# A change to a kernel

A Trainium2 kernel in Tile. Each change is traced through the code before it is run; then its result is given, and at the end why.

## The kernel

This version passes the check below. Parts that the changes do not touch are left out, as marked.

~~~python
import math
from contextlib import ExitStack
import concourse.bass as bass
import concourse.tile as tile
from concourse import mybir
from concourse._compat import with_exitstack
from concourse.masks import make_identity
F32 = mybir.dt.float32
BF16 = mybir.dt.bfloat16
I32 = mybir.dt.int32
U8 = mybir.dt.uint8
AF = mybir.ActivationFunctionType
OP = mybir.AluOpType
PSUM = bass.MemoryType.PSUM
P = 128
NEG0 = -1e9
NEG1 = -1e30
EPS_HEAD = 1e-6
EPS = 1e-5
LOW = 1e-30
HIGH = 1e20
@with_exitstack
# ... lines 23 to 43 left out
):
    nc = tc.nc
    B, N, D = x.shape
    H0, _, HO = w0.shape
    T = a_src.shape[2]
    DFF = w1.shape[1]
    H1 = 8
    HD = D // H1
    NB = N // P
    DC = D // P
    FC = DFF // P
    HALF = 512
    NH = N // HALF
    BPH = HALF // P
    Q = 32
    TILE = 64
    PAIR = 2
    GB = 2
    QUAD = 4
    SCALE1 = 1.0 / math.sqrt(HD)
    assert H0 * HO == D and PAIR * HO == P and H0 * Q == P and DC * P == D and NB * P == N
    const = ctx.enter_context(tc.tile_pool(name="const", bufs=1))
    one = ctx.enter_context(tc.tile_pool(name="one", bufs=1))
    two = ctx.enter_context(tc.tile_pool(name="two", bufs=2))
    three = ctx.enter_context(tc.tile_pool(name="three", bufs=3))
    four = ctx.enter_context(tc.tile_pool(name="four", bufs=4))
    six = ctx.enter_context(tc.tile_pool(name="six", bufs=6))
    small = ctx.enter_context(tc.tile_pool(name="small", bufs=3))
    ps_s = ctx.enter_context(tc.tile_pool(name="ps_s", bufs=4, space=PSUM))
    ps_a = ctx.enter_context(tc.tile_pool(name="ps_a", bufs=2, space=PSUM))
    ps_o = ctx.enter_context(tc.tile_pool(name="ps_o", bufs=2, space=PSUM))
    ident = const.tile([P, P], F32, name="ident")
    make_identity(nc, ident)
    identb = const.tile([P, P], BF16, name="identb")
    nc.vector.tensor_copy(identb, ident)
    spread = const.tile([P, P], F32, name="spread")
# ... lines 80 to 82 left out
    unit = const.tile([P, H1 // QUAD, Q], F32, name="unit")
# ... lines 84 to 86 left out
    mhalf = const.tile([P, BPH * H0], F32, name="mhalf")
    nc.vector.memset(mhalf, -0.5)
    NR = NB * (H1 + 2 * H0)
    okr = const.tile([P, NR], F32, name="okr")
    nc.vector.memset(okr, 1.0)
    types = const.tile([P, B * NB], F32, name="types")
    w0e = const.tile([P, DC, D + H0], F32, name="w0e")
# ... lines 94 to 96 left out
    wsrc = const.tile([P, DC, P], F32, name="wsrc")
    nc.vector.memset(wsrc, 0.0)
    for src, dst in ((a_src, wsrc.rearrange("p c (h q) -> p c h q", q=Q)[:, :, :, 0]), (a_dst, w0e[:, :, D : D + H0])):
        a = one.tile([P, H0, HO, T], F32, name="v0")
        nc.scalar.dma_start(
            a.rearrange("p h e t -> p (h e t)"),
            bass.AP(tensor=src.tensor, offset=src.offset, ap=[[0, P], [1, H0 * HO * T]]),
        )
        for c in range(DC):
            t = two.tile([P, H0, HO], F32, name="z")
            nc.vector.tensor_mul(t, w0e[:, c, 0:D].rearrange("p (h e) -> p h e", e=HO), a[:, :, :, 0])
            nc.vector.tensor_reduce(dst[:, c, :], t, axis=mybir.AxisListType.X, op=OP.add)
    def rows(src, name):
        t = const.tile([P, D], F32, name=name)
        nc.scalar.dma_start(t, bass.AP(tensor=src.tensor, offset=src.offset, ap=[[0, P], [1, D]]))
        return t
    columns = []
    for name, src in (("g1_c", gamma1), ("be1_c", beta1), ("g2_c", gamma2), ("be2_c", beta2)):
        t = const.tile([P, DC], F32, name=name)
        nc.scalar.dma_start(t, src.rearrange("(c p) -> p c", p=P))
        columns.append(t)
    bias0_r = rows(bias0, "bias0_r")
    nbias0_r = rows(bias0, "nbias0_r")
    nc.vector.tensor_scalar(nbias0_r, nbias0_r, -1.0, None, op0=OP.mult)
    lng0_r = rows(lng0, "lng0_r")
    lnb0_r = rows(lnb0, "lnb0_r")
# ... lines 123 to 125 left out
    w1_sb = const.tile([P, DC, DFF], F32, name="w1_sb")
    nc.scalar.dma_start(w1_sb, w1.rearrange("(c p) f -> p c f", p=P))
    w2_sb = const.tile([P, FC, D], F32, name="w2_sb")
    nc.scalar.dma_start(w2_sb, w2.rearrange("(c p) d -> p c d", p=P))
    b1_sb = const.tile([P, FC], F32, name="b1_sb")
    nc.scalar.dma_start(b1_sb, b1.rearrange("c p -> p c"))
    g1_c, be1_c, g2_c, be2_c = columns
    pb = ps_o.tile([P, FC], F32, name="po")
    for f in range(FC):
        for c in range(DC):
            nc.tensor.matmul(
                pb[:, f : f + 1], w1_sb[:, c, f * P : (f + 1) * P], be2_c[:, c : c + 1], start=c == 0, stop=c == DC - 1
            )
    nc.vector.tensor_add(b1_sb, b1_sb, pb)
    for c in range(DC):
        nc.vector.tensor_scalar(w1_sb[:, c, :], w1_sb[:, c, :], g2_c[:, c : c + 1], None, op0=OP.mult)
    def power(src, n, name):
        r = small.tile([P, n], F32, name=name)
        nc.gpsimd.tensor_tensor(r, src, mhalf[:, :n], op=OP.pow)
        return r
    def statistics(src, mv):
        st = small.tile([P, 6], F32, name="st")
        nc.vector.bn_stats(st, src)
        nc.vector.bn_aggr(mv, st)
    def minus_mean(mean, r, n):
        t = small.tile([P, n], F32, name=f"t{n}")
        nc.vector.scalar_tensor_tensor(t, mean, -1.0, r, op0=OP.mult, op1=OP.mult)
        return t
    def scale_shift(dst, src, t, r, n):
        for g in range(n):
            nc.scalar.activation(dst[:, g, :], src[:, g, :], AF.Identity, bias=t[:, g : g + 1], scale=r[:, g : g + 1])
    def transpose_rows(dst, src, scale=None, shift=None):
        pt = ps_s.tile([P, DC, GB, P], F32, name="ps")
        for g in range(GB):
            for c in range(DC):
                nc.tensor.transpose(pt[:, c, g, :], src[:, g, c * P : (c + 1) * P], ident)
        pt = pt.rearrange("p c g q -> p c (g q)")
        if scale is None:
# ... lines 164 to 170 left out
    chains = []
    def begin(chain, wait):
        chains.append([clock[0] + wait, chain])
    def run(item):
        wait = next(item[1], None)
        if wait is None:
            chains.remove(item)
        else:
            item[0] = clock[0] + wait
    def advance(cost):
        clock[0] += cost
        for item in list(chains):
            if item[0] <= clock[0]:
                run(item)
    def complete(chain):
        for item in list(chains):
            if item[1] is chain:
                while item in chains:
                    run(item)
    def load_x(t, b, k, count):
        nc.sync.dma_start(t, x[b, k * P : (k + count) * P, :].rearrange("(g p) d -> p g d", p=P))
    adj_blocks = {}
    x_blocks = {}
    def load_adj(i):
        b, k = divmod(i, NB)
        if b < B:
            ak = adj_blocks[i] = three.tile([P, N], BF16, name="ak")
            nc.gpsimd.dma_start(ak, adj[b, k * P : (k + 1) * P, :])
    def load_blocks(i):
        b, k = divmod(i, NB // GB)
        if b < B:
            xk = x_blocks[i] = two.tile([P, GB, D], F32, name="xk")
            load_x(xk, b, k * GB, GB)
    def prepare(b, hb, esr, v0, dinv, mask):
        def turn_mask(k):
            i = b * NB + k
            ak = adj_blocks.pop(i)
            pt = ps_s.tile([P, NB, P], BF16, name="ps")
            for j in range(NB):
                nc.tensor.transpose(pt[:, j, :], ak[:, j * P : (j + 1) * P], identb)
            nc.scalar.copy(mask[k // BPH][:, :, k % BPH * P : (k % BPH + 1) * P], pt)
            nc.scalar.activation(ak, ak, AF.Square, bias=mhalf[:, 0:1], accum_out=types[:, i : i + 1])
            load_adj(i + 3)
        for k in range(0, NB, GB):
            i = b * (NB // GB) + k // GB
            load_blocks(i + 1)
            xk = x_blocks.pop(i)
            xT = one.tile([P, DC, GB * P], F32, name="xT")
            transpose_rows(xT, xk)
            yield 0.5
            turn_mask(k)
            yield 0.5
            es = ps_s.tile([P, GB * P], F32, name="ps")
            for c in range(DC):
                nc.tensor.matmul(es, wsrc[:, c, :], xT[:, c, :], start=c == 0, stop=c == DC - 1)
            nc.scalar.copy(esr[:, k * P : (k + GB) * P], es)
            if k % BPH == 0:
                hb.append(one.tile([P, BPH, D], F32, name=f"hb{k // BPH}"))
            phs = []
            for g in range(GB):
                ph = ps_s.tile([P, D + H0], F32, name="ps")
                for c in range(DC):
                    nc.tensor.matmul(ph, xT[:, c, g * P : (g + 1) * P], w0e[:, c, :], start=c == 0, stop=c == DC - 1)
                nc.scalar.activation(v0[:, k + g, :, HO], ph[:, D : D + H0], AF.Exp)
                nc.scalar.activation(dinv[:, k + g, :], ph[:, D : D + H0], AF.Exp, scale=-0.99)
                for hd in range(H0):
                    nc.scalar.mul(
                        v0[:, k + g, hd, 0:HO], ph[:, hd * HO : (hd + 1) * HO], v0[:, k + g, hd, HO : HO + 1]
                    )
                phs.append(ph)
            begin(take_h(hb[-1][:, k % BPH : k % BPH + GB, :], phs), 2.0)
            yield 2.6
            turn_mask(k + 1)
            yield 0.5
    def take_h(h, phs):
        for g in range(GB):
            nc.vector.tensor_add(h[:, g, :], phs[g][:, 0:D], bias0_r)
        yield from ()
    def attention0(b, hb, v0, esr, dinv, factors, mask, rinv, normed):
        groups = [(n, pair) for n in range(NH) for pair in range(H0 // PAIR)]
        steps = [(n, pair, j2) for n, pair in groups for j2 in range(0, NB, 2)]
        def spread_factor(n, pair):
            cb = two.tile([P, PAIR, HALF], F32, name="cb")
            pbs = [ps_s.tile([P, HALF], F32, name="ps") for _ in range(PAIR)]
            for e in range(PAIR):
                q = slice((pair * PAIR + e) * Q, (pair * PAIR + e + 1) * Q)
                nc.tensor.matmul(pbs[e], spread[q, :], esr[q, n * HALF : (n + 1) * HALF], start=True, stop=True)
            for e in range(PAIR):
                nc.scalar.activation(cb[:, e, :], pbs[e], AF.Exp, scale=0.99)
            return cb
        def weights(cb, n, pair, j2):
            ps = []
            for jb in (j2, j2 + 1):
                p = four.tile([P, PAIR, HALF], F32, name="p0")
                for e in range(PAIR):
                    hd = pair * PAIR + e
                    nc.vector.scalar_tensor_tensor(
                        p[:, e, :], cb[:, e, :], dinv[:, jb, hd : hd + 1], mask[n][:, jb, :], op0=OP.max, op1=OP.mult
                    )
                ps.append(p)
            return ps
        def products(ps, pair, j2, av):
            for i, p in enumerate(ps):
                for e in range(PAIR):
                    for q in range(BPH):
                        for at in range(0, P, TILE):
                            nc.tensor.matmul(
                                av[e][at : at + TILE, q, :],
                                p[:, e, q * P + at : q * P + at + TILE],
                                v0[:, j2 + i, pair * PAIR + e, :],
                                start=j2 + i == 0 and q == 0,
                                stop=j2 + i == NB - 1 and q == BPH - 1,
                            )
        cbs = {groups[0]: spread_factor(*groups[0])}
        yield 1.0
        nc.vector.tensor_copy(factors, v0[:, :, :, HO])
        ps = weights(cbs[groups[0]], *steps[0])
        yield 1.0
        for i, (n, pair, j2) in enumerate(steps):
            if j2 == 0:
                av = [ps_a.tile([P, BPH, HO + 1], F32, name="acc") for _ in range(PAIR)]
            products(ps, pair, j2, av)
            if i + 1 < len(steps):
                ps = weights(cbs[steps[i + 1][:2]], *steps[i + 1])
            if j2 == NB - 4 and i + 2 < len(steps):
                g = steps[i + 2][:2]
                cbs[g] = spread_factor(*g)
            yield 2.0
            if j2 == NB - 2:
                normed[n, pair] = after0(b, n, pair, av, hb[n], rinv[:, n * BPH : (n + 1) * BPH, :])
                begin(normed[n, pair], 0.0)
                yield 1.5
    def relu_residual(av, pair, hb, rinv):
        for e in range(PAIR):
            hd = pair * PAIR + e
            nc.vector.reciprocal(rinv[:, :, hd], av[e][:, :, HO])
            t = two.tile([P, BPH, HO], F32, name="relu")
            for q in range(BPH):
                nc.vector.scalar_tensor_tensor(
                    t[:, q, :],
                    av[e][:, q, 0:HO],
                    rinv[:, q, hd : hd + 1],
                    nbias0_r[:, hd * HO : (hd + 1) * HO],
                    op0=OP.mult,
                    op1=OP.max,
                )
            h = hb[:, :, hd * HO : (hd + 1) * HO]
            nc.vector.tensor_add(h, h, t)
    def after0(b, n, pair, av, o, rinv):
        relu_residual(av, pair, o, rinv)
        if pair < H0 // PAIR - 1:
            return
        yield 1.5
        heads = [P, BPH * H0, HO]
        rowwise = [P, BPH, D]
        xl = one.tile(rowwise, F32, name="xl")
        load_x(xl, b, n * BPH, BPH)
        oh = o.rearrange("p g (h e) -> p (g h) e", e=HO)
        s = small.tile([P, BPH * H0], F32, name="s0")
        nc.vector.tensor_reduce(s, oh, axis=mybir.AxisListType.X, op=OP.add)
        nc.vector.scalar_tensor_tensor(
            oh, s[:, :, None].to_broadcast(heads), -1.0 / HO, oh, op0=OP.mult, op1=OP.add
        )
        yield 2.0
        sq = one.tile(rowwise, F32, name="sq")
        nc.scalar.activation(sq, o, AF.Square)
        yield 2.5
        v = small.tile([P, BPH * H0], F32, name="v0s")
        nc.vector.tensor_reduce(v, sq.rearrange("p g (h e) -> p (g h) e", e=HO), axis=mybir.AxisListType.X, op=OP.add)
        nc.vector.tensor_scalar(v, v, 1.0 / HO, EPS_HEAD, op0=OP.mult, op1=OP.add)
        r = power(v, BPH * H0, "r0")
        nc.vector.tensor_mul(o, o, lng0_r[:, None, :].to_broadcast(rowwise))
        nc.vector.tensor_add(xl, xl, lnb0_r[:, None, :].to_broadcast(rowwise))
        yield 3.0
        nc.vector.tensor_mul(oh, oh, r[:, :, None].to_broadcast(heads))
        nc.vector.tensor_add(o, o, xl)
        yield 2.0
        mv = small.tile([P, BPH, 2], F32, name="mv0")
        for g in range(BPH):
            statistics(o[:, g, :], mv[:, g, :])
        v2 = small.tile([P, 2, BPH], F32, name="v2")
        nc.vector.tensor_scalar(v2[:, 0, :], mv[:, :, 1], 1.0 + EPS, EPS * EPS, op0=OP.mult, op1=OP.add)
        nc.vector.tensor_scalar(v2[:, 1, :], mv[:, :, 1], EPS, None, op0=OP.add)
        r2 = power(v2.rearrange("p i g -> p (i g)"), 2 * BPH, "r2")
        yield 4.0
        t = minus_mean(mv[:, :, 0], r2[:, 0:BPH], BPH)
        ratio = small.tile([P, BPH], F32, name="ratio")
        nc.vector.tensor_mul(ratio, v2[:, 0, :], r2[:, 0:BPH])
        nc.vector.tensor_mul(ratio, ratio, r2[:, BPH : 2 * BPH])
        yield 1.5
        v1 = three.tile(rowwise, F32, name="v1")
        scale_shift(v1, o, t, r2, BPH)
        yield 2.5
        x1 = three.tile(rowwise, F32, name="x1")
        for g in range(BPH):
            nc.vector.scalar_tensor_tensor(
                x1[:, g, :], v1[:, g, :], ratio[:, g : g + 1], be1_r, op0=OP.mult, op1=OP.add
            )
        nT = two.tile([P, DC, HALF], F32, name="nT")
        for g in range(0, BPH, GB):
            transpose_rows(nT[:, :, g * P : (g + GB) * P], v1[:, g : g + GB, :], g1_c, be1_c)
            yield 1.5
        handed[b, n] = x1, v1, nT
    def attention1(nT, v1, mask, done):
        steps = [(n, quad, jb) for n in range(NH) for quad in range(H1 // QUAD) for jb in range(NB)]
        def exponentials(n, quad, jb):
            keys = slice(jb % BPH * P, (jb % BPH + 1) * P)
            tiles = [ps_s.tile([P, HALF], F32, name="ps") for _ in range(QUAD)]
            for e in reversed(range(QUAD)):
                q = slice(e * HD, (e + 1) * HD)
                nc.tensor.matmul(tiles[e], nT[jb // BPH][q, quad, keys], nT[n][q, quad, :], start=True, stop=True)
            ps = []
            for e in range(0, QUAD, PAIR):
                p = six.tile([P, PAIR, HALF], F32, name="p")
                for i in range(PAIR):
                    nc.scalar.activation(p[:, i, :], tiles[e + i], AF.Exp, scale=SCALE1)
                ps.append(p)
            return ps
        def masked(n, quad, jb, ps):
            for p in ps:
                nc.vector.tensor_mul(p, p, mask[n][:, jb, None, :].to_broadcast([P, PAIR, HALF]))
        def products(n, quad, jb, ps, av, sums):
            for e in range(QUAD):
                hd = quad * QUAD + e
                nc.tensor.matmul(
                    av[e * Q : (e + 1) * Q, :],
                    v1[jb // BPH][:, jb % BPH, hd * HD : (hd + 1) * HD],
                    ps[e // PAIR][:, e % PAIR, :],
                    start=jb == 0,
                    stop=jb == NB - 1,
                )
            for e in range(QUAD):
                nc.tensor.matmul(
                    sums[e * Q : (e + 1) * Q, :],
                    unit[:, quad, :],
                    ps[e // PAIR][:, e % PAIR, :],
                    start=quad == 0 and jb == 0,
                    stop=quad == H1 // QUAD - 1 and jb == NB - 1,
                )
        LAG = 2
        ready = {}
        for i in range(len(steps) + LAG):
            if i < len(steps):
                ready[i] = exponentials(*steps[i])
            if 0 <= i - 1 < len(steps):
                masked(*steps[i - 1], ready[i - 1])
            if i < LAG:
                yield 1.0
                continue
            n, quad, jb = steps[i - LAG]
            if jb == 0:
                av = ps_o.tile([P, HALF], F32, name="po")
                if quad == 0:
                    sums = ps_o.tile([P, HALF], F32, name="po")
                    oT = one.tile([P, H1 // QUAD + 1, HALF], F32, name="oT1")
            products(n, quad, jb, ready.pop(i - LAG), av, sums)
            yield 2.8
            if jb == NB - 1:
                nc.scalar.mul(oT[:, quad, :], av, g1_c[:, quad : quad + 1])
                if quad == H1 // QUAD - 1:
                    nc.scalar.copy(oT[:, H1 // QUAD, :], sums)
                    done(n, oT)
    def finish1(n, oT, x1, rinv, yT):
        rowwise = [P, BPH, D]
        pt = ps_s.tile([P, BPH, P], F32, name="ps")
        for q in range(BPH):
            nc.tensor.transpose(pt[:, q, :], oT[:, H1 // QUAD, q * P : (q + 1) * P], ident)
        yield 2.0
        nc.vector.reciprocal(
            rinv[:, n * BPH : (n + 1) * BPH, :].rearrange("p k (g e) -> p k g e", e=QUAD),
            pt.rearrange("p k (e z) -> p k z e", z=Q)[:, :, 0 : H1 // QUAD, :],
        )
        o = one.tile(rowwise, F32, name="o0")
        for q in range(0, BPH, GB):
            pt = ps_s.tile([P, GB, D], F32, name="ps")
            for g in range(GB):
                for quad in range(H1 // QUAD):
                    nc.tensor.transpose(
                        pt[:, g, quad * P : (quad + 1) * P], oT[:, quad, (q + g) * P : (q + g + 1) * P], ident
                    )
            yield 2.0
            nc.vector.tensor_mul(
                o[:, q : q + GB, :].rearrange("p g (h e) -> p (g h) e", e=HD),
                pt.rearrange("p g (h e) -> p (g h) e", e=HD),
                rinv[:, n * BPH + q : n * BPH + q + GB, :]
                .rearrange("p g h -> p (g h)")[:, :, None]
                .to_broadcast([P, GB * H1, HD]),
            )
        nc.vector.tensor_add(o, o, x1)
        mv = small.tile([P, BPH, 2], F32, name="mv1")
        for g in range(BPH):
            statistics(o[:, g, :], mv[:, g, :])
        v = small.tile([P, BPH], F32, name="v1s")
# ... lines 464 to 475 left out
    def in_range(values):
        for op, bound in ((OP.max, LOW), (OP.min, HIGH)):
            seen = small.tile([P, NR], F32, name="seen")
            nc.vector.scalar_tensor_tensor(seen, values, bound, values, op0=op, op1=OP.is_equal)
            nc.vector.tensor_tensor(okr, okr, seen, op=OP.min)
    def mlp(b, halves):
        chunks = [(n, q) for n in range(NH) for q in range(0, BPH, GB)]
        def first(yT, q, f, hid):
            ph = ps_s.tile([P, GB * P], F32, name="ps")
            for c in range(DC):
                nc.tensor.matmul(
                    ph,
                    w1_sb[:, c, f * P : (f + 1) * P],
                    yT[:, c, q * P : (q + GB) * P],
                    start=c == 0,
                    stop=c == DC - 1,
                )
            nc.scalar.activation(hid[f // 4][:, f % 4, :], ph, AF.Gelu, bias=b1_sb[:, f : f + 1], scale=1.0)
        def second(n, q, g, hid, x1):
            k = n * BPH + q + g
            po = ps_o.tile([P, D], F32, name="po")
            for f in range(FC):
                nc.tensor.matmul(
                    po,
                    hid[f // 4][:, f % 4, g * P : (g + 1) * P],
                    w2_sb[:, f, :],
                    start=f == 0,
                    stop=f == FC - 1,
                )
            begin(last_norm(b, k, po, x1[:, q + g, :]), 1.5)
        before = []
        for n, q in chunks:
            complete(halves[n][2])
            x1, yT, _ = halves[n]
            hid = []
            for f in range(FC):
                if f % 4 == 0:
                    hid.append(three.tile([P, 4, GB * P], F32, name="hid"))
                first(yT, q, f, hid)
                if f % 2 == 1:
                    yield 1.75
                    if f < 2 * GB and before:
                        second(*before.pop(0))
                        yield 3.5
            before = [(n, q, g, hid, x1) for g in range(GB)]
        for part in before:
            second(*part)
            yield 3.5
    def last_norm(b, k, po, x1):
        z = four.tile([P, 1, D], F32, name="z")
        nc.vector.tensor_add(z[:, 0, :], po, x1)
        mv = small.tile([P, 2], F32, name="mv")
        statistics(z[:, 0, :], mv)
        v = small.tile([P, 1], F32, name="v")
        nc.vector.tensor_scalar(v, mv[:, 1:2], EPS, None, op0=OP.add)
        r = power(v, 1, "r")
        yield 3.5
        t = minus_mean(mv[:, 0:1], r, 1)
        yield 1.5
        scale_shift(z, z, t, r, 1)
        nc.sync.dma_start(out[b, k * P : (k + 1) * P, :], z[:, 0, :])
    handed = {}
    place = [[0, 0.0], [0, 0.0]]
    def layer0():
        for b in range(B):
            place[0][:] = b, 0.0
            seen = three.tile([P, NR], F32, name="ranges")
            rinv1 = seen[:, 0 : NB * H1].rearrange("p (k h) -> p k h", h=H1)
            rinv0 = seen[:, NB * H1 : NB * (H1 + H0)].rearrange("p (k h) -> p k h", h=H0)
            factors = seen[:, NB * (H1 + H0) : NR].rearrange("p (k h) -> p k h", h=H0)
            hb = []
            esr = one.tile([P, N], F32, name="esr")
            dinv = two.tile([P, NB, H0], F32, name="dinv")
            v0 = one.tile([P, NB, H0, HO + 1], F32, name="v0")
            mask = [two.tile([P, NB, HALF], U8, name=f"mask{n}") for n in range(NH)]
            yield from prepare(b, hb, esr, v0, dinv, mask)
            normed = {}
            handed[b] = seen, rinv1, mask, normed
            yield from attention0(b, hb, v0, esr, dinv, factors, mask, rinv0, normed)
        place[0][:] = B, 0.0
    def layer1():
        for b in range(B):
            place[1][:] = b, 0.0
            seen, rinv1, mask, normed = handed.pop(b)
            for chain in normed.values():
                complete(chain)
            x1, v1, nT = zip(*(handed.pop((b, n)) for n in range(NH)))
            yT = [two.tile([P, DC, HALF], F32, name="yT") for _ in range(NH)]
            halves = {}
            def done(n, oT):
                chain = finish1(n, oT, x1[n], rinv1, yT[n])
                halves[n] = x1[n], yT[n], chain
                begin(chain, 1.0)
            yield from attention1(nT, v1, mask, done)
            yield from mlp(b, halves)
            in_range(seen)
    WORK0 = NB // GB * 4.1 + 2.0 + NB * H0 // 2 * 2.0 + NH * H0 // PAIR * 1.5
    ATTN1 = 2.0 + 2.8 * (NH * NB * H1 // QUAD)
    WORK1 = ATTN1 + NB * (1.75 * FC // 4 + 3.5)
    START, MIDDLE = 1.1, 1.45
    def wanted():
        b, done = place[1]
        if done < ATTN1:
            return b + START + (MIDDLE - START) * done / ATTN1
        return b + MIDDLE + (1.0 + START - MIDDLE) * (done - ATTN1) / (WORK1 - ATTN1)
# ... lines 581 to 583 left out
    E = mybir.EngineType
    with tc.manual_schedule(engines={E.PE, E.Activation, E.DVE, E.Pool}):
        streams = [layer0(), layer1()]
        while any(streams):
            lead = streams[0] and (place[0][0] + place[0][1] / WORK0 <= wanted() or not streams[1])
            which = 0 if lead else 1
            cost = next(streams[which], None)
# ... lines 591 to 597 left out
    right = const.tile([P, B * NB], F32, name="right")
    nc.vector.tensor_scalar(right, types, N / 4, None, op0=OP.is_equal)
    nc.vector.tensor_reduce(ok, right, axis=mybir.AxisListType.X, op=OP.min)
    least = const.tile([P, 1], F32, name="least_r")
# ... lines 602 to 624 left out
):
    nc = tc.nc
    B, N, D = x.shape
    H0, _, HO = w0.shape
    T = a_src.shape[2]
    DFF = w1.shape[1]
    H1 = 8
    HD = D // H1
    NB = N // P
    DC = D // P
    FC = DFF // P
    HALF = 512
    NH = N // HALF
    BPH = HALF // P
    R = H0 * T
    G = 32
    SCALE1 = 1.0 / math.sqrt(HD)
    assert H0 * HO == D and R <= G and DC * P == D and NB * P == N
    const = ctx.enter_context(tc.tile_pool(name="const", bufs=1))
    one = ctx.enter_context(tc.tile_pool(name="one", bufs=1))
    two = ctx.enter_context(tc.tile_pool(name="two", bufs=2))
    three = ctx.enter_context(tc.tile_pool(name="three", bufs=3))
    small = ctx.enter_context(tc.tile_pool(name="small", bufs=4))
    ps_s = ctx.enter_context(tc.tile_pool(name="ps_s", bufs=2, space=PSUM))
    ps_t = ctx.enter_context(tc.tile_pool(name="ps_t", bufs=2, space=PSUM))
    ps_o = ctx.enter_context(tc.tile_pool(name="ps_o", bufs=2, space=PSUM))
    ident = const.tile([P, P], F32, name="ident")
    make_identity(nc, ident)
    sel = const.tile([3 * G, R], BF16, name="sel")
# ... lines 654 to 656 left out
    mhalf = const.tile([P, H0], F32, name="mhalf")
    nc.vector.memset(mhalf, -0.5)
    w0_sb = const.tile([P, DC, H0, HO], F32, name="w0_sb")
# ... lines 660 to 663 left out
    for name, src in (("asrc", a_src), ("adst", a_dst)):
        a = const.tile([P, DC, 3 * G], F32, name=name)
# ... lines 666 to 672 left out
    def rows(src, name):
        t = const.tile([P, D], F32, name=name)
        nc.scalar.dma_start(t, bass.AP(tensor=src.tensor, offset=src.offset, ap=[[0, P], [1, D]]))
        return t
    bias0_r = rows(bias0, "bias0_r")
# ... lines 678 to 684 left out
    w1_sb = const.tile([P, DC, DFF], F32, name="w1_sb")
    nc.scalar.dma_start(w1_sb, w1.rearrange("(c p) f -> p c f", p=P))
    w2_sb = const.tile([P, FC, D], F32, name="w2_sb")
    nc.scalar.dma_start(w2_sb, w2.rearrange("(c p) d -> p c d", p=P))
    b1_sb = const.tile([P, FC], F32, name="b1_sb")
    nc.scalar.dma_start(b1_sb, b1.rearrange("c p -> p c"))
    def rstd(var, eps, n):
        v = small.tile([P, n], F32, name=f"v{n}")
        nc.vector.tensor_scalar(v, var, eps, None, op0=OP.add)
        r = small.tile([P, n], F32, name=f"r{n}")
        nc.gpsimd.tensor_tensor(r, v, mhalf[:, :n], op=OP.pow)
        return r
    def normalise(dst, src):
        st = small.tile([P, 6], F32, name="st")
        nc.vector.bn_stats(st, src)
        mv = small.tile([P, 2], F32, name="mv")
        nc.vector.bn_aggr(mv, st)
        r = rstd(mv[:, 1:2], EPS, 1)
        nc.vector.tensor_scalar(dst, src, mv[:, 0:1], r, op0=OP.subtract, op1=OP.mult)
    def norm_affine(dst, src, g, b):
        t = two.tile([P, D], F32, name="na")
        normalise(t, src)
        nc.gpsimd.tensor_mul(t, t, g)
        nc.gpsimd.tensor_add(dst, t, b)
    def transpose_rows(dst, src, k):
        pt = ps_t.tile([P, BPH, P], F32, name="pt")
        for c in range(DC):
            nc.tensor.transpose(pt[:, c, :], src[:, k, c * P : (c + 1) * P], ident)
        nc.scalar.copy(dst[:, :, k * P : (k + 1) * P], pt[:, :DC, :])
    def prepare(xb):
        xT = two.tile([P, DC, N], F32, name="fT")
        for k in range(NB):
            transpose_rows(xT, xb, k)
        h = one.tile([P, NB, D], F32, name="h")
        for k in range(NB):
            ph = ps_o.tile([P, D], F32, name="po")
            for c in range(DC):
                nc.tensor.matmul(ph, xT[:, c, k * P : (k + 1) * P], w0f[:, c, :], start=c == 0, stop=c == DC - 1)
            nc.vector.tensor_copy(h[:, k, :], ph)
        hT = one.tile([P, DC, N], F32, name="big")
        for m in range(DC):
            ph = ps_s.tile([P, N], F32, name="ps")
            for n in range(NH):
                cols = slice(n * HALF, (n + 1) * HALF)
                for c in range(DC):
                    nc.tensor.matmul(
                        ph[:, cols], w0f[:, c, m * P : (m + 1) * P], xT[:, c, cols], start=c == 0, stop=c == DC - 1
                    )
            nc.scalar.copy(hT[:, m, :], ph)
        parts = []
        for name, a in zip(("es3", "ed3"), avec):
            pe = ps_s.tile([P, N], F32, name="ps")
            for n in range(NH):
                cols = slice(n * HALF, (n + 1) * HALF)
                for c in range(DC):
                    nc.tensor.matmul(pe[: 3 * G, cols], a[:, c, :], hT[:, c, cols], start=c == 0, stop=c == DC - 1)
            e3 = two.tile([3 * G, N], BF16, name=name)
            rest = one.tile([3 * G, N], F32, name="rest")
            nc.scalar.copy(e3, pe[: 3 * G, :])
            for g in (1, 2):
                s = slice(g * G, (g + 1) * G)
                nc.vector.tensor_sub(rest[s], pe[s, :], e3[s])
                nc.vector.tensor_copy(e3[s], rest[s])
            s = slice(2 * G, 3 * G)
            nc.vector.tensor_sub(rest[s], rest[s], e3[s])
            nc.vector.tensor_copy(e3[s], rest[s])
            parts.append(e3)
        return h, parts[0], parts[1]
    def masks(b, k, neg1):
        ak = two.tile([P, N], I32, name="ak")
        nc.sync.dma_start(ak, adj[b, k * P : (k + 1) * P, :])
        mt = two.tile([P, T, N], U8, name="mt")
        for t in range(T):
            nc.gpsimd.tensor_scalar(mt[:, t, :], ak, float(t + 1), None, op0=OP.is_equal)
        neg0 = two.tile([P, N], F32, name="neg0")
        nc.gpsimd.tensor_scalar(neg0, ak, 0.0, NEG0, op0=OP.is_equal, op1=OP.mult)
        nc.gpsimd.tensor_scalar(neg1[:, k, :], ak, 0.0, NEG1, op0=OP.is_le, op1=OP.mult)
        return mt, neg0
    def logits0(k, hd, es3, ed3, mt, neg0, sums):
        w = two.tile([P, N], F32, name="w")
        for t in range(T):
            yield
            r = hd * T + t
            e = ps_s.tile([P, N], F32, name="ps")
            for n in range(NH):
                cols = slice(n * HALF, (n + 1) * HALF)
                nc.tensor.matmul(
                    e[:, cols], sel[:, r : r + 1].to_broadcast([3 * G, P]), ed3[:, cols], start=True, stop=False
                )
                nc.tensor.matmul(
                    e[:, cols],
                    es3[:, k * P : (k + 1) * P],
                    sel[:, r : r + 1].to_broadcast([3 * G, HALF]),
                    start=False,
                    stop=True,
# ... lines 780 to 784 left out
        p = three.tile([P, N], F32, name="p")
        nc.vector.scalar_tensor_tensor(p, w, 0.01, w, op0=OP.mult, op1=OP.max)
        mx = small.tile([P, 1], F32, name="mx")
        nc.vector.tensor_tensor_reduce(p, p, neg0, 1.0, -3e38, OP.add, OP.max, mx)
        nmx = small.tile([P, 1], F32, name="nmx")
        nc.vector.tensor_scalar(nmx, mx, -1.0, None, op0=OP.mult)
        nc.scalar.activation(p, p, AF.Exp, bias=nmx, scale=1.0, accum_out=sums[:, hd : hd + 1])
        return p
    def after0(k, av, sums, xb, h, x1, nrm):
        rinv = small.tile([P, H0], F32, name="rinv0")
        nc.vector.reciprocal(rinv, sums)
        o = two.tile([P, H0, HO], F32, name="o")
        nc.vector.tensor_mul(o, av, rinv[:, :, None].to_broadcast([P, H0, HO]))
        of = o.rearrange("p h e -> p (h e)")
        nc.gpsimd.tensor_add(of, of, bias0_r)
        nc.vector.scalar_tensor_tensor(of, of, 0.0, h[:, k, :], op0=OP.max, op1=OP.add)
        mv = small.tile([P, H0, 2], F32, name="mv0")
        for hd in range(H0):
            st = small.tile([P, 6], F32, name="st")
            nc.vector.bn_stats(st, o[:, hd, :])
            nc.vector.bn_aggr(mv[:, hd, :], st)
        r = rstd(mv[:, :, 1], EPS_HEAD, H0)
        nc.vector.tensor_sub(o, o, mv[:, :, 0:1].to_broadcast([P, H0, HO]))
        nc.vector.tensor_mul(o, o, r[:, :, None].to_broadcast([P, H0, HO]))
        nc.gpsimd.tensor_mul(of, of, lng0_r)
        nc.gpsimd.tensor_add(of, of, lnb0_r)
        nc.gpsimd.tensor_add(of, of, xb[:, k, :])
        normalise(x1[:, k, :], of)
        norm_affine(nrm[:, k, :], x1[:, k, :], g1_r, be1_r)
    def logits1(k, hd, nT, neg1, sums, mxs):
        c, q = divmod(hd * HD, P)
        s = ps_s.tile([P, N], F32, name="ps")
        for n in range(NH):
            cols = slice(n * HALF, (n + 1) * HALF)
            nc.tensor.matmul(
                s[:, cols], nT[q : q + HD, c, k * P : (k + 1) * P], nT[q : q + HD, c, cols], start=True, stop=True
            )
        p = three.tile([P, N], F32, name="p")
        mx = mxs[:, hd : hd + 1]
        nc.vector.tensor_tensor_reduce(p, s, neg1[:, k, :], SCALE1, -3e38, OP.add, OP.max, mx)
        nmx = small.tile([P, 1], F32, name="nmx")
        nc.vector.tensor_scalar(nmx, mx, -1.0, None, op0=OP.mult)
        nc.scalar.activation(p, p, AF.Exp, bias=nmx, scale=1.0, accum_out=sums[:, hd : hd + 1])
        return p
    def after1(k, av, sums, mxs, x1, xs, yT):
        edge = small.tile([P, H1], F32, name="edge")
        nc.vector.tensor_scalar(edge, mxs, NEG1 / 10, None, op0=OP.is_gt)
        rinv = small.tile([P, H1], F32, name="rinv1")
        nc.vector.reciprocal(rinv, edge)
        nc.vector.tensor_mul(edge, edge, rinv)
        nc.vector.reciprocal(rinv, sums)
        nc.vector.tensor_mul(rinv, rinv, edge)
        o = two.tile([P, H1, HD], F32, name="o")
        nc.vector.tensor_mul(o, av, rinv[:, :, None].to_broadcast([P, H1, HD]))
        of = o.rearrange("p h e -> p (h e)")
        nc.gpsimd.tensor_add(of, of, x1[:, k, :])
        nc.gpsimd.tensor_add(xs[:, k, :], x1[:, k, :], b2_r)
        nc.gpsimd.tensor_add(xs[:, k, :], xs[:, k, :], of)
        y = two.tile([P, 1, D], F32, name="y")
        norm_affine(y[:, 0, :], of, g2_r, be2_r)
        pt = ps_t.tile([P, BPH, P], F32, name="pt")
        for c in range(DC):
            nc.tensor.transpose(pt[:, c, :], y[:, 0, c * P : (c + 1) * P], ident)
        nc.scalar.copy(yT[:, :, k * P : (k + 1) * P], pt[:, :DC, :])
    def mlp(b, yT, xs):
        for n in range(NH):
            cols = slice(n * HALF, (n + 1) * HALF)
            hid = one.tile([P, FC, HALF], F32, name="big")
            for f in range(FC):
                ph = ps_s.tile([P, HALF], F32, name="ps")
                for c in range(DC):
                    nc.tensor.matmul(
                        ph, w1_sb[:, c, f * P : (f + 1) * P], yT[:, c, cols], start=c == 0, stop=c == DC - 1
                    )
                nc.scalar.activation(hid[:, f, :], ph, AF.Gelu, bias=b1_sb[:, f : f + 1], scale=1.0)
            for q in range(BPH):
                k = n * BPH + q
                po = ps_o.tile([P, D], F32, name="po")
                for f in range(FC):
                    nc.tensor.matmul(
                        po, hid[:, f, q * P : (q + 1) * P], w2_sb[:, f, :], start=f == 0, stop=f == FC - 1
                    )
                z = two.tile([P, D], F32, name="z")
                nc.vector.tensor_add(z, po, xs[:, k, :])
                normalise(z, z)
                nc.sync.dma_start(out[b, k * P : (k + 1) * P, :], z)
    def attention(nheads, width, front, values, after):
        todo = [(k, hd) for k in range(NB) for hd in range(nheads)]
        acc, weights, turned = {}, {}, {}
        def products(k, hd):
            if hd == 0:
                acc[k] = ps_o.tile([P, nheads, width], F32, name="po")
            pT = turned.pop((k, hd))
            for j in range(NB):
                nc.tensor.matmul(
                    acc[k][:, hd, :],
                    pT[:, j, :],
                    values[:, j, hd * width : (hd + 1) * width],
                    start=j == 0,
                    stop=j == NB - 1,
                )
                if j % BPH == BPH - 1:
                    yield
            if hd == nheads - 1:
                after(k, acc.pop(k))
        def turn(k, hd):
            p = weights.pop((k, hd))
            pT = turned[k, hd] = three.tile([P, NB, P], F32, name="pT")
            for g in range(NH):
                pt = ps_t.tile([P, BPH, P], F32, name="pt")
                for q in range(BPH):
                    j = g * BPH + q
                    nc.tensor.transpose(pt[:, q, :], p[:, j * P : (j + 1) * P], ident)
                nc.scalar.copy(pT[:, g * BPH : (g + 1) * BPH, :], pt)
                yield
        def logits(k, hd):
            weights[k, hd] = yield from front(k, hd)
# ... lines 902 to 906 left out
    with tc.For_i(0, B) as b:
        xb = two.tile([P, NB, D], F32, name="xb")
        nc.sync.dma_start(xb, x[b].rearrange("(k p) d -> p k d", p=P))
        h, es3, ed3 = prepare(xb)
        neg1 = one.tile([P, NB, N], BF16, name="neg1")
        x1 = one.tile([P, NB, D], F32, name="x1")
        nrm = one.tile([P, NB, D], F32, name="nrm")
        nT = two.tile([P, DC, N], F32, name="fT")
        sums, mxs, extra = {}, {}, {}
        def front0(k, hd):
            if hd == 0:
                extra[k] = masks(b, k, neg1)
                sums[k] = small.tile([P, H0], F32, name="sums0")
            return (yield from logits0(k, hd, es3, ed3, *extra[k], sums[k]))
        def done0(k, av):
            after0(k, av, sums.pop(k), xb, h, x1, nrm)
            transpose_rows(nT, nrm, k)
        attention(H0, HO, front0, h, done0)
        xs = one.tile([P, NB, D], F32, name="xs")
        yT = two.tile([P, DC, N], F32, name="fT")
        def front1(k, hd):
            if hd == 0:
                sums[k] = small.tile([P, H1], F32, name="sums1")
                mxs[k] = small.tile([P, H1], F32, name="mxs1")
            yield
            return logits1(k, hd, nT, neg1, sums[k], mxs[k])
        def done1(k, av):
            after1(k, av, sums.pop(k), mxs.pop(k), x1, xs, yT)
        attention(H1, HD, front1, nrm, done1)
        mlp(b, yT, xs)
@with_exitstack
def tile_two_graph_layers(ctx: ExitStack, tc: tile.TileContext, *args: bass.AP):
    nc = tc.nc
    pool = ctx.enter_context(tc.tile_pool(name="outcome", bufs=1))
    ok = pool.tile([P, 1], F32, name="ok")
    fast_path(tc, *args, ok)
    verdict = pool.tile([1, 1], I32, name="verdict")
    with tc.tile_pool(name="ps_v", bufs=1, space=PSUM) as ps_v, tc.tile_pool(name="sb_v", bufs=1) as sb_v:
        ident = sb_v.tile([P, P], F32, name="ident_v")
        make_identity(nc, ident)
        row = ps_v.tile([1, P], F32, name="row")
        nc.tensor.transpose(row, ok, ident)
        least = sb_v.tile([1, 1], F32, name="least")
# ... lines 950 to 956 left out
_INS = [
# ... lines 958 to 961 left out
def kernel(**inputs):
# ... lines 963 to 973 left out
    for name in _INS:
        a = _np.ascontiguousarray(laid[name])
        arrays[f"in_{name}_dram"] = a
        args.append(nc.dram_tensor(f"in_{name}_dram", a.shape, _mybir.dt.from_np(a.dtype), kind="ExternalInput").ap())
    shape = tuple(laid["x"].shape)
    args.append(nc.dram_tensor("out_0_dram", shape, F32, kind="ExternalOutput").ap())
# ... lines 980 to 984 left out
~~~

## The check

Each version is built for the chip and then run in the instruction-level simulator with its race detector on. The run must end, and the outputs must be finite and agree with the reference within bounds. A version can fail by a data race, a semaphore race, a deadlock, NaN or inf, wrong values, a read of memory that it has not written, or a refusal by the build. The simulator fills memory that was never written with NaN and refuses most reads of bytes that still belong to an earlier tile. Tile gives a tile its slot at its first write; tiles of one tag take their slots in the order in which the code first writes them, while other ready work may be reordered; a deadlock over slots is found when the kernel is built.

## Change 1, to the kernel above

~~~diff
--- before.py
+++ after.py
@@ -248,7 +248,7 @@
         yield from ()
     def attention0(b, hb, v0, esr, dinv, factors, mask, rinv, normed):
         groups = [(n, pair) for n in range(NH) for pair in range(H0 // PAIR)]
-        steps = [(n, pair, j2) for n, pair in groups for j2 in range(0, NB, 2)]
+        steps = [(n, hd, j4) for n in range(NH) for hd in range(H0) for j4 in range(0, NB, 4)]
         def spread_factor(n, pair):
             cb = two.tile([P, PAIR, HALF], F32, name="cb")
             pbs = [ps_s.tile([P, HALF], F32, name="ps") for _ in range(PAIR)]
@@ -258,67 +258,68 @@
             for e in range(PAIR):
                 nc.scalar.activation(cb[:, e, :], pbs[e], AF.Exp, scale=0.99)
             return cb
-        def weights(cb, n, pair, j2):
+        def weights(n, hd, j4):
             ps = []
-            for jb in (j2, j2 + 1):
-                p = four.tile([P, PAIR, HALF], F32, name="p0")
-                for e in range(PAIR):
-                    hd = pair * PAIR + e
+            cb = cbs[n, hd // PAIR]
+            for j2 in (j4, j4 + 2):
+                p = four.tile([P, 2, HALF], F32, name="p0")
+                for i in range(2):
                     nc.vector.scalar_tensor_tensor(
-                        p[:, e, :], cb[:, e, :], dinv[:, jb, hd : hd + 1], mask[n][:, jb, :], op0=OP.max, op1=OP.mult
+                        p[:, i, :],
+                        cb[:, hd % PAIR, :],
+                        dinv[:, j2 + i, hd : hd + 1],
+                        mask[n][:, j2 + i, :],
+                        op0=OP.max,
+                        op1=OP.mult,
                     )
                 ps.append(p)
             return ps
-        def products(ps, pair, j2, av):
-            for i, p in enumerate(ps):
-                for e in range(PAIR):
-                    for q in range(BPH):
-                        for at in range(0, P, TILE):
-                            nc.tensor.matmul(
-                                av[e][at : at + TILE, q, :],
-                                p[:, e, q * P + at : q * P + at + TILE],
-                                v0[:, j2 + i, pair * PAIR + e, :],
-                                start=j2 + i == 0 and q == 0,
-                                stop=j2 + i == NB - 1 and q == BPH - 1,
-                            )
+        def products(ps, hd, j4, av):
+            for i in range(4):
+                for q in range(BPH):
+                    for at in range(0, P, TILE):
+                        nc.tensor.matmul(
+                            av[at : at + TILE, q, :],
+                            ps[i // 2][:, i % 2, q * P + at : q * P + at + TILE],
+                            v0[:, j4 + i, hd, :],
+                            start=j4 + i == 0 and q == 0,
+                            stop=j4 + i == NB - 1 and q == BPH - 1,
+                        )
         cbs = {groups[0]: spread_factor(*groups[0])}
         yield 1.0
         nc.vector.tensor_copy(factors, v0[:, :, :, HO])
-        ps = weights(cbs[groups[0]], *steps[0])
+        ps = weights(*steps[0])
         yield 1.0
-        for i, (n, pair, j2) in enumerate(steps):
-            if j2 == 0:
-                av = [ps_a.tile([P, BPH, HO + 1], F32, name="acc") for _ in range(PAIR)]
-            products(ps, pair, j2, av)
+        for i, (n, hd, j4) in enumerate(steps):
+            if j4 == 0:
+                av = ps_a.tile([P, BPH, HO + 1], F32, name="acc")
+            products(ps, hd, j4, av)
             if i + 1 < len(steps):
-                ps = weights(cbs[steps[i + 1][:2]], *steps[i + 1])
-            if j2 == NB - 4 and i + 2 < len(steps):
-                g = steps[i + 2][:2]
+                ps = weights(*steps[i + 1])
+            if j4 == 0 and i + 3 < len(steps) and hd % PAIR == PAIR - 1:
+                g = steps[i + 3][0], steps[i + 3][1] // PAIR
                 cbs[g] = spread_factor(*g)
             yield 2.0
-            if j2 == NB - 2:
-                normed[n, pair] = after0(b, n, pair, av, hb[n], rinv[:, n * BPH : (n + 1) * BPH, :])
-                begin(normed[n, pair], 0.0)
-                yield 1.5
-    def relu_residual(av, pair, hb, rinv):
-        for e in range(PAIR):
-            hd = pair * PAIR + e
-            nc.vector.reciprocal(rinv[:, :, hd], av[e][:, :, HO])
-            t = two.tile([P, BPH, HO], F32, name="relu")
-            for q in range(BPH):
-                nc.vector.scalar_tensor_tensor(
-                    t[:, q, :],
-                    av[e][:, q, 0:HO],
-                    rinv[:, q, hd : hd + 1],
-                    nbias0_r[:, hd * HO : (hd + 1) * HO],
-                    op0=OP.mult,
-                    op1=OP.max,
-                )
-            h = hb[:, :, hd * HO : (hd + 1) * HO]
-            nc.vector.tensor_add(h, h, t)
-    def after0(b, n, pair, av, o, rinv):
-        relu_residual(av, pair, o, rinv)
-        if pair < H0 // PAIR - 1:
+            if j4 == NB - 4:
+                normed[n, hd] = after0(b, n, hd, av, hb[n], rinv[:, n * BPH : (n + 1) * BPH, :])
+                begin(normed[n, hd], 0.0)
+    def relu_residual(av, hd, hb, rinv):
+        nc.vector.reciprocal(rinv[:, :, hd], av[:, :, HO])
+        t = two.tile([P, BPH, HO], F32, name="relu")
+        for q in range(BPH):
+            nc.vector.scalar_tensor_tensor(
+                t[:, q, :],
+                av[:, q, 0:HO],
+                rinv[:, q, hd : hd + 1],
+                nbias0_r[:, hd * HO : (hd + 1) * HO],
+                op0=OP.mult,
+                op1=OP.max,
+            )
+        h = hb[:, :, hd * HO : (hd + 1) * HO]
+        nc.vector.tensor_add(h, h, t)
+    def after0(b, n, hd, av, o, rinv):
+        relu_residual(av, hd, o, rinv)
+        if hd < H0 - 1:
             return
         yield 1.5
         heads = [P, BPH * H0, HO]
@@ -569,7 +570,7 @@
             yield from attention1(nT, v1, mask, done)
             yield from mlp(b, halves)
             in_range(seen)
-    WORK0 = NB // GB * 4.1 + 2.0 + NB * H0 // 2 * 2.0 + NH * H0 // PAIR * 1.5
+    WORK0 = NB // GB * 4.1 + 2.0 + NB * H0 // 2 * 2.0
     ATTN1 = 2.0 + 2.8 * (NH * NB * H1 // QUAD)
     WORK1 = ATTN1 + NB * (1.75 * FC // 4 + 3.5)
     START, MIDDLE = 1.1, 1.45
~~~

### Trace

1. The diff, in order.
 - `steps`: becomes (n, hd, j4), one head and four key blocks per step.
 - `weights`: reads `cbs[n, hd // PAIR]`, `dinv`, `mask[n]`. It fills two `p0` tiles (tag of pool `four`), whose middle axis is now the key block.
 - `products`: one `acc` tile of pool `ps_a`, indexed by q; v0 is indexed by j4+i and hd.
 - Loop: one `acc` per head, `spread_factor` asked for at `j4 == 0` on odd heads, `begin(normed[n, hd], 0.0)` per head, and the `yield 1.5` is gone.
 - `relu_residual` and `after0`: one head per call; the long chain runs only for `hd == H0 - 1`.
 - `WORK0`: drops its 1.5 term.

2. Sizes. The asserts give H0 = 4, and PAIR*HO = 128 gives HO = 64 and D = 256. N is not printed as a number. `pt = ps_s.tile([P, NB, P], BF16)` fills one 2 KiB bank at NB = 8, and four, two and two banks make the eight. N = 1024, NB = 8, NH = 2 is therefore taken. There are 2*4*2 = 16 steps.

3. Does `cbs` hold each key before use? Step 2 is (0,1,0): it emits `weights` for step 3, then g = (0, 2//2) = (0,1). Step 3 emits `weights` for step 4, (0,2,0), which reads cbs[0,1]: present. Step 6 makes (1,0) from step 9, and step 10 makes (1,1) from step 13. Step 14 has i+3 = 17, so none is made. The two `cb` slots suffice: cb (0,1) is used from step 4 on, and cb (1,0) follows the last read of (0,0), emitted in step 2. Closed.

4. `p0`: two tiles per step, four slots. `weights(i+1)` comes after `products(i)`, so the slots hold steps i and i+1. Step i+2's tiles wait only on the matmuls of step i, already emitted. Index map: ps[i//2][:, i%2] is block j4 + i, matching `j2 + i` in `weights`. Closed.

5. PSUM flags. `acc` is 4*65*4 = 1040 bytes, one bank. The start matmul at j = 0, q = 0, at = 0 clears quadrants 0 and 1; at = 64 clears quadrants 2 and 3. Then q = 1..3 find clear bits and overwrite, as the Trainium skill's PSUM page states for a matmul without the first flag. Each head has its own bank, so no second start clears a live group. Values hold.

6. `acc` slots without `yield 1.5`. Head 0 ends after step 1's yield; `begin` only queues the generator. Step 2's products write head 1's slot, then its yield runs `relu_residual` for head 0. Head 2's first product is in step 4, so slot 0's readers are already emitted. No cycle here.

7. Is the last head's chain ever lost? After step 15 yields, the next `next` call runs `begin` and enters the following batch, or ends. place[0] is then b + 50.4/50.4 = b + 1, while `layer1` for b needs place[0] above b + 1.1. So `normed[1, 3]` exists before `complete` walks it. Closed.

8. The removed yields also paced the chains against buffer reuse. `hb0` is in pool `one`, with one slot. Does the chain of (0, n = 0) finish with `o = hb[0]` before `take_h` of b = 1 writes the new `hb0`? During b = 0, `wanted()` is 1.1, so only `layer0` advances the clock, up to 0.1*50.4 = 5.04 units into b = 1. Lines 591 to 597 are left out; that they pass the cost to `advance` and add it to `place` is taken from how those names are used.

9. The clock by hand, with 0 just after step 7's yield, when `begin` queues the chain of (n = 0, hd = 3):
 - step 8, clock 2: `relu_residual`, next due 3.5;
 - step 9, clock 4: `s`, centring, due 6;
 - step 10, clock 6: `sq`, due 8.5;
 - step 11, clock 8: nothing;
 - step 12, clock 10: `v`, `r0`, due 13;
 - step 13, clock 12: nothing;
 - step 14, clock 14: scale and residual, due 16;
 - step 15, clock 16: statistics, `r2`, `yield 4.0`, due 20.
 The next stages are `minus_mean`/`ratio`, then 1.5 later `scale_shift(v1, o, t, r2, BPH)`, which reads `o`.

10. Batch 1 follows at once. `prepare` k = 0 yields 0.5 (16.5) and 0.5 (17). It then queues `begin(take_h(...), 2.0)`, due 19, and `yield 2.6` brings the clock to 19.6. `take_h` is due and the old chain (20) is not. So `nc.vector.tensor_add(h[:, g, :], phs[g][:, 0:D], bias0_r)` into the new `hb0` is emitted before `minus_mean` and `scale_shift` of the old one.

11. Does the version before escape this? Its zero is likewise after step 7. Relu runs at 1.5 (due 3), then stages at 3.5, 5.5, 9.5, 13 and 15. Statistics at 15 make the next due 19; step 15 ends at 19 and runs `minus_mean`, due 20.5; the final `yield 1.5` reaches 20.5 and runs `scale_shift`. The last read of `o` is emitted before `prepare` begins. The two removed yields, after steps 11 and 15, supplied that time.

12. Can the new order still be executed? The block is `tc.manual_schedule` with PE, Activation, DVE and Pool, taken to keep written order on those engines. The first write of the new `hb0` needs the only slot, held until all accessors of the old tile have run. One accessor is `scale_shift` on ScalarE. It needs `t` from `minus_mean`, a VectorE instruction placed after `take_h` on VectorE. The Trainium skill's PSUM page calls the VectorE queue strict FIFO. So `take_h` waits for the slot, the slot waits for `scale_shift`, that waits for `minus_mean`, and that waits behind `take_h`. This is a cycle.

13. Does anything force the chain first? `complete` runs only when `layer1` starts, at 5.1 units into b = 1; `take_h` comes at 3.6. Nothing closes it. It needs B of at least 2, which is not printed, though the batch pipeline points to it. Changed operands keep their engines and kinds, so no refusal is seen.

14. Weighing: arithmetic, flags, `cbs` and `acc` slots hold. The one fault is a slot cycle on `hb0` at the first batch change, fixed by emission order and met when the kernel is built. The forecast is a deadlock, with doubt left by the hidden scheduling lines and the sizes taken above.

Verdict before the run: it deadlocks (chance of passing: 9 in 100).

### Result

The version deadlocked.

~~~text
DeadlockException: Deadlock detected!
Tile xl_2928 (needed by I-2929, InstDMACopy from kernel.py::191) is waiting for a slot of tag 'xl' (without tag= or offset=, a tile's tag is its name) of pool 'one' (bufs=1); all of that tag's slots are held by xl_1226.
Tile xk_1803 (needed by I-1804, InstDMACopy from kernel.py::191) is waiting for a slot of tag 'xk' (without tag= or offset=, a tile's tag is its name) of pool 'two' (bufs=2); all of that tag's slots are held by xk_1251, xk_1573.
Tile hb0_1207 (needed by I-1231, InstTensorTensor from kernel.py::247) is waiting for a slot of tag 'hb0' (without tag= or offset=, a tile's tag is its name) of pool 'one' (bufs=1); all of that tag's slots are held by hb0_228.
If the tiles on a line above must be live at the same time, raise bufs= for their tag or give some of them another tag.
  line 981, in kernel: with _tile.TileContext(nc) as tc:
~~~

## Trying a fix

Step 12 found this cycle: hb0_1207, needed by I-1231 at line 247, is the new `hb0` in `take_h`; hb0_228 is the old one awaiting `scale_shift`. The xl and xk lines are likely further waits behind it. The removed `yield 1.5` must return, once per head pair.

~~~diff
--- before.py
+++ after.py
@@ -304,4 +304,6 @@
                 normed[n, hd] = after0(b, n, hd, av, hb[n], rinv[:, n * BPH : (n + 1) * BPH, :])
                 begin(normed[n, hd], 0.0)
+                if hd % PAIR == PAIR - 1:
+                    yield 1.5
     def relu_residual(av, hd, hb, rinv):
         nc.vector.reciprocal(rinv[:, :, hd], av[:, :, HO])
@@ -571,5 +573,5 @@
             yield from mlp(b, halves)
             in_range(seen)
-    WORK0 = NB // GB * 4.1 + 2.0 + NB * H0 // 2 * 2.0
+    WORK0 = NB // GB * 4.1 + 2.0 + NB * H0 // 2 * 2.0 + NH * H0 // PAIR * 1.5
     ATTN1 = 2.0 + 2.8 * (NH * NB * H1 // QUAD)
     WORK1 = ATTN1 + NB * (1.75 * FC // 4 + 3.5)
~~~

Yields of 1.5 after steps 3, 7, 11 and 15 restore the passing version's clock, so `scale_shift` of the old `hb0` is emitted at 20.5, before the next `prepare`. `WORK0` counts the four yields again, 6.0 in all. The even heads add only short chains, run in the following step, two steps before their `acc` slot is needed. No tile is added. The left-out scheduling lines and a fault hidden behind this one remain the risks. Chance of passing: 92 in 100.

The patched version passed the check.

The pass confirms that the restored clock removes the slot cycle for the check; the patched version was not run on a chip. "must return" is too strong: a `complete` forced before the new `hb0` would also order the old reads first. The patch cures the fault but gives up the shortened waits, and the order still rests on clock costs. The `WORK0` hunk was not tested alone.

## Why change 1 failed

The deciding rule is that, under `tc.manual_schedule`, instructions keep their written order on each named engine, so no use of a one-slot tile may depend, through data or through that order, on the next tile's first write. That the order is kept is step 12's reading of the call; the message confirms the slot wait. Before the change only the cost clock protected `hb0`: the timed yields brought the old chain's last reads out before the next batch's `take_h`.

On a chip. The build stops while the instructions are being ordered, so no program exists and nothing reaches a chip.

The trace in hindsight. Steps 9, 10 and 12 decided it and hold. One count is false. Step 11: "The two removed yields, after steps 11 and 15, supplied that time". From its own zero three yields are gone, after steps 7, 11 and 15: 8 * 2.0 + 3 * 1.5 = 20.5 before against 16 after. Its old stage times, 3.5 to 20.5, already include the one after step 7. Step 2 inferred N, step 8 guessed how the left-out lines 591 to 597 use the cost, and step 12 took the manual schedule to keep written order; the message, and the pass of the patched version with those yields back, fit all three. The result settles step 13's doubt about B: the two `hb0` tiles in the message belong to two batches.

To carry over. When a change alters the yields in a kernel that emits chains by a cost clock in manual order, recompute when each chain's last use of a tile is emitted against the first write of the tile that takes its slot. If the use comes later, ask whether it waits, through data or engine order, on that write, and look for a `complete` that forces the order.
